# A change to a kernel

A Trainium2 kernel in raw Bass. Each change is traced through the code before it is run; then its result is given, and at the end why.

## The inputs

From the reference program:

~~~python
kernel_name = 'mk_flamingo_gated_d1_seqx_r8_ee8ec2'
~~~

The reference program's inputs, by name, type and shape:

~~~text
x: float32 [32, 128, 128]
ctx_1024: float32 [32, 128, 128]
g_xattn: float32 [1]
g_ffn: float32 [1]
L0_xattn_Wqkv: float32 [128, 384]
L0_xattn_bqkv: float32 [384]
L0_xattn_Wqkv_aux: float32 [128, 384]
L0_xattn_bqkv_aux: float32 [384]
L0_xattn_Wo: float32 [128, 128]
L0_xattn_bo: float32 [128]
L0_xattn_g: float32 [16]
L0_ffn_gate_w: float32 [64, 128]
L0_ffn_gate_bias: float32 [64]
L0_ffn_We_gate: float32 [64, 128, 64]
L0_ffn_We_up: float32 [64, 128, 64]
L0_ffn_We_down: float32 [64, 64, 128]
L0_ffn_Ws_gate: float32 [128, 64]
L0_ffn_Ws_up: float32 [128, 64]
L0_ffn_Ws_down: float32 [64, 128]
~~~

## The kernel

This version passes the check below. Parts that the changes do not touch are left out, as marked.

~~~python
from contextlib import ExitStack
import concourse.bass as bass
from concourse import mybir
F32 = mybir.dt.float32
F32R = mybir.dt.float32r
BF16 = mybir.dt.bfloat16
FP16 = mybir.dt.float16
ALU = mybir.AluOpType
ACT = mybir.ActivationFunctionType
AXX = mybir.AxisListType.X
P = 128
H, DH = 16, 8
# ... lines 13 to 15 left out
ROWS_S = 6 * DH
SHIFT = 60
# ... lines 18 to 28 stand in the diff
ROUNDS = UNITS // 2
E, F = 64, 64
# ... lines 31 to 33 left out
class Map:
    def __init__(self, nc, base, end):
        self.nc, self.at, self.end = nc, base, end
# ... lines 37 to 44 left out
def wait(eng, sem, value):
    if isinstance(value, int) and value <= 0:
        return
    eng.wait_ge(sem, value)
# ... lines 49 to 52 left out
def build(nc, x, ctx, g_xattn, g_ffn, Wqkv, bqkv, Wqkv_aux, bqkv_aux, Wo, bo, g_head,
          gate_w, gate_bias, We_gate, We_up, We_down, Ws_gate, Ws_up, Ws_down, out):
    NB = x.shape[0]
    CH = 2
    TC = CH * P
    base = (nc.sbuf_base + 63) // 64 * 64
    end = nc.sbuf_usable_end
    BODIES = NB // (2 * CH)
    x2d = nc.dram_tensor("x2_scratch", (NB, P, P), F32, kind="Internal").ap()
    q_d = nc.dram_tensor("q_scratch", (NB // CH, PART + 1, P, CH, P), BF16, kind="Internal").ap()
    q0_d = nc.dram_tensor("first_q_scratch", (CH, PART + 1, P, P), BF16, kind="Internal").ap()
    k0_d = nc.dram_tensor("first_k_scratch", (CH, PART + 2, P, 2, P), BF16, kind="Internal").ap()
    k_d = nc.dram_tensor("k_scratch", (NB // CH, PART + 2, P, CH, 2, P), BF16, kind="Internal").ap()
    with ExitStack() as ctx_:
# ... lines 67 to 73 stand in the diff
            names[name] = ctx_.enter_context(nc.semaphore(name))
            return names[name]
# ... lines 76 to 79 left out
        tg_x = keep("tg_x", [P, 1], F32)
        tg_f = keep("tg_f", [P, 1], F32)
        gw_in = keep("gw_in", [E, P], F32)
        gbias = keep("gbias", [P, E], F32)
        xld = keep("xld", [P, 4, P], F32)
        g_in, xl_in = sem("gate_loaded"), sem("x2_loaded_for_norm")
        NEX = E + 2
        NP = NEX // 2
# ... lines 88 to 93 left out
        w_in = [sem(f"{n}_weights_loaded") for n in ("expert", "shared", "last_expert")]
# ... lines 95 to 111 left out
        def _(sp):
# ... lines 113 to 115 left out
        def _(pool):
# ... lines 117 to 119 left out
        def _(act):
            v["experts_act"](act, *v["attention_act"](act))
        @block.vector
        def _(dve):
            v["experts_dve"](dve, *v["attention_dve"](dve))
        @block.tensor
# ... lines 126 to 132 stand in the diff
    ident, ident_bf, tg_x, tg_f = v["ident"], v["ident_bf"], v["tg_x"], v["tg_f"]
    w_raw, w_lo, w_hi, w_in = v["w_raw"], v["w_lo"], v["w_hi"], v["w_in"]
    cw_one = v["cw_one"]
    NEX, NP, gwT, wts_d, cw_in, cwb, GP = (v[n] for n in ("NEX", "NP", "gwT", "wts_d", "cw_in", "cwb", "GP"))
    xhi, xlo = v["xhi0"], v["xlo0"]
    NB, CH, TC = v["NB"], v["CH"], v["TC"]
    gw_in, gbias, xld, g_in, xl_in = v["gw_in"], v["gbias"], v["xld"], v["g_in"], v["xl_in"]
    NC = NB // CH
    BODY = 2 * CH
    LOOPS = NB // BODY
# ... lines 143 to 145 left out
    HH = H // 2
    x2 = [m(f"x2_{i}", [P, CH, P], F32) for i in range(2)]
    late = NC - 3
# ... lines 149 to 172 left out
    xcT_at = m.at
    xcT = [m(f"xcT{i}", [P, 2, TC], F32) for i in range(2)]
    full_q = m_cw("full_q", [P, CH, P], F32)
    full_k = m_cw("full_k", [P, CH, 2, P], F32)
    parts_q = [m_cw(f"parts_q{i}", [P, PART, CH * P], BF16) for i in range(2)]
# ... lines 178 to 184 stand in the diff
    nmaxT = m("nmaxT", [4 * H, P], BF16)
    osb = m("osb", [P, 4, P], F32)
    rden = m("rden", [P, H, 2], F32)
    att = m("att", [P, 2, H, DH], F32)
    attT = m("attT", [P, 2, P], F32)
    wob = attT
# ... lines 191 to 194 left out
    ones = m("ones", [P, P], F32)
# ... lines 196 to 198 left out
    bo_row = m("bo_row", [P, P], F32)
# ... lines 200 to 225 left out
    s_bank, st_bank, o_bank, misc = psum[0:2], psum[2:4], psum[4:6], psum[6:8]
# ... lines 227 to 237 left out
    v_zero = sem("v_cleared")
    tanh_ok = sem("tanh_ready")
    cstep_a, cstep_v = sem("const_step_act"), sem("const_step_dve")
    wo_ok, bo_mm, bo_ok = sem("wo_gated"), sem("bo_projected"), sem("bo_row_ready")
# ... lines 242 to 244 left out
    stats_ok, mv_ok, var_ok, rstd_ok, xn_ok = (sem(n) for n in ("ln_stats", "ln_mv", "ln_var", "ln_rstd", "xn_ready"))
# ... lines 246 to 248 left out
    qk_ev, ka_ev, v_ev = sem("qk_copied"), sem("ka_copied"), sem("v_ready")
# ... lines 250 to 255 left out
    s_mm, mx_ok = sem("scores_for_max"), sem("max_taken")
    nm_neg, nm_hi, nm_ok, nm_mm, nm_ev = (sem(n) for n in (
# ... lines 258 to 263 left out
    at_mm, at_ev, wo_mm = sem("att_transposed"), sem("attT_ready"), sem("wo_done")
# ... lines 265 to 267 left out
    fc_ok, fg_mm, fg_ev = sem("first_consts"), sem("gate_w_transposed"), sem("gate_wT_ready")
    fst_ok, fmv_ok, fvar_ok, frs_ok, fxn_ok = (sem(f"first_{n}") for n in ("stats", "mv", "var", "rstd", "xn"))
    fxt_mm, fhi_ok, fxT_ok, flo_ok = (sem(f"first_{n}") for n in ("x2_transposed", "xhi", "xT", "xlo"))
    flg_mm, fe_ok, fs_ok, frt, frd_ok, frw_ok, fwt_mm = (sem(f"first_{n}") for n in (
# ... lines 272 to 282 left out
    EACH_E = 10
    FIRST_E = E // LOOPS
    LAST_E = E - FIRST_E - EACH_E * (LOOPS - 3)
# ... lines 286 to 292 stand in the diff
    ROUTE_AT = {(2, 1): (0, 1 / 4), (2, 3): (2 / 4, 3 / 4, 1), (2, 4): (2, 3), (2, 5): (4, 5), (2, 6): (6, 7),
                (2, 7): (8,), (3, 3): (9, 10), (3, 4): (11, 12), (3, 5): (13,)}
    STATS_AT = ((2, 7), (3, 3), (3, 5))
# ... lines 296 to 322 left out
    def on_sp(sp):
# ... lines 324 to 341 left out
        def load_stack_q(n):
            s = n % NST
            wait(sp, st_mm, UNITS * CH * (n - NST + 1))
# ... lines 345 to 348 left out
        def load_stack_k(n):
            s = n % NST
            wait(sp, st_mm, UNITS * CH * (n - NST + 1))
# ... lines 352 to 390 left out
        def small_weights(j):
            if j == 0:
                sp.dma_start(gw_in[:], v["gate_w"]).then_inc(g_in, 16)
                sp.dma_start(gbias[:], one(v["gate_bias"]).to_broadcast([P, E])).then_inc(g_in, 16)
            else:
                sp.dma_start(w_raw[:, 0, NP - 1, 0:F], v["Ws_gate"]).then_inc(w_in[1], 16)
                sp.dma_start(w_raw[:, 0, NP - 1, F:P], v["Ws_up"]).then_inc(w_in[1], 16)
                for part in range(2):
                    sp.dma_start(w_raw[part * F:(part + 1) * F, 2, NP - 1, :], v["Ws_down"]).then_inc(w_in[1], 16)
        def store_x2(n, i):
            wait(sp, x2_ok, CH * (n + 1))
            sp.dma_start(x2_v[n], x2[i][:]).then_inc(x2_st[i], 16)
# ... lines 403 to 408 left out
        sp.dma_start(bo_row[:], one(v["bo"]).to_broadcast([P, P])).then_inc(wo_in, 16)
# ... lines 410 to 461 left out
        sp.wait_ge(lo_ok, SPLITS * NC)
        for i in range(2):
            sp.wait_ge(q_st[i], 32 * (NC // 2 - 1 + i))
            sp.wait_ge(k_st[i], 32 * (NC // 2 - 1 + i))
# ... lines 466 to 473 left out
    def on_pool(pool):
# ... lines 475 to 481 left out
        pool.memset(ones[:], 1.0).then_inc(kones_ok, 1)
# ... lines 483 to 488 left out
        def root_and_shift(n):
            wait(pool, mv_ok, n + 1)
# ... lines 491 to 498 left out
        def split(n, half, c):
            e, i = SPLITS * n + half * (c + 1), n % 2
            at = slice(0, TC) if half == 0 else slice(c * TC, (c + 1) * TC)
# ... lines 502 to 504 left out
            wait(pool, (qk_ev, ka_ev)[half], n + 1)
# ... lines 506 to 527 left out
        def clear_shift(b):
            n, c = b // CH, b % CH
            wait(pool, st_mm, UNITS * (b + 1))
# ... lines 531 to 539 left out
        def clear_v(i):
            pool.memset(V[i][:], 0.0).then_inc(v_zero, 1)
            pool.wait_ge(v_zero, 3 * i + 1)
            pool.memset(V[i][:, 0, :, :, DH], 1.0).then_inc(v_zero, 1)
            pool.memset(V[i][:, 1, :, :, 2 * DH + 1], 1.0).then_inc(v_zero, 1)
# ... lines 545 to 554 left out
        for half in range(2):
# ... lines 556 to 558 left out
        for half in range(2):
# ... lines 560 to 573 left out
        def rest_of(q):
            pool.wait_ge(cv_hi, q + 1)
# ... lines 576 to 582 stand in the diff
                if 0 < n and b - 1 + CH * NST < NB:
                    pool.wait_ge(lo_ok, SPLITS * (n + 3))
                    clear_shift(b - 1)
                if n == 0:
                    pool.wait_ge(bo_ok, 1)
                bias_res(n)
                if n == NC - 2:
                    pool.wait_ge(st_mm, UNITS * b)
                    pool.wait_ge(xb_ok, n + 1)
                    pool.memset(f_wT[E:NEX, :], 1.0).then_inc(fc_ok, 1)
                    pool.wait_ge(fc_ok, 3)
                if left == 1 and j == 1:
# ... lines 595 to 607 left out
    def on_act(act):
        gate_side(act, 0)
        act.dma_start(tg_x[:], one(v["g_xattn"]).to_broadcast([P, 1])).then_inc(gate_in, 16)
# ... lines 611 to 615 left out
        act.activation(out_by_width(wqk[:, 0, :]), by_width(wqkv[:, 0, :]), ACT.Copy).then_inc(wqk_ok, 1)
        act.activation(out_by_width(wqk[:, 1, :]), by_width(wqkv[:, 1, :]), ACT.Copy).then_inc(wqk_ok, 1)
        act.activation(out_by_width(wqk[:, 2, :]), by_width(wqkva[:, 1, :]), ACT.Copy).then_inc(wqk_ok, 1)
# ... lines 619 to 628 left out
        def gates():
            act.wait_ge(gate_in, 16 * 6)
            act.activation(ge[:], gc[:], ACT.Exp, scale=-1.0).then_inc(cstep_a, 1)
            act.activation(tg_x[:], tg_x[:], ACT.Tanh).then_inc(tanh_ok, 1)
            act.activation(tg_f[:], tg_f[:], ACT.Tanh).then_inc(tanh_ok, 1)
        def evac_t(n, i):
            wait(act, t_mm, n + 1)
            act.activation(xcT[i][:].rearrange("p a t -> p (a t)"), misc[1][:], ACT.Copy).then_inc(t_ev, 1)
        def copy_qk(n):
            wait(act, qk_mm, n + 1)
            wait(act, lo_ok, SPLITS * n)
            for o, t in ((0, full_q[:]), (1, full_k[:, :, 0, :])):
                ins = act.activation(t, misc[0][:, o * TC:(o + 1) * TC].rearrange("p (c t) -> p c t", c=CH),
                                     ACT.Identity, bias=bcol[:, o:o + 1])
            ins.then_inc(qk_ev, 1)
        def copy_first_ka(n):
            wait(act, ka_mm, n + 1)
            act.activation(full_k[:, :, 1, :], misc[0][:, 0:TC].rearrange("p (c t) -> p c t", c=CH),
                           ACT.Identity, bias=bcol[:, 2:3]).then_inc(ka_ev, 1)
        def copy_v(n, i):
            wait(act, v_mm, n + 1)
            for a in range(2):
                c0 = a * (DH + 1)
                ins = act.activation(V[i][:, a, :, :, c0:c0 + DH],
                                     misc[0][:, a * TC:(a + 1) * TC].rearrange("p (c h d) -> p c h d", h=H, d=DH),
                                     ACT.Copy)
            ins.then_inc(v_ev, 1)
        def shift_rows(b):
            wait(act, nm_ev, b + 1)
            act.dma_start(q_of(b // CH)[SHIFT:SHIFT + 8, :, b % CH, :], nmaxT[:]).then_inc(shift, 16)
        def exps(b, r):
            pair = ROUNDS * b + r
            wait(act, st_mm, 2 * (pair + 1))
            wait(act, pv_ok, 2 * (pair + 1 - RP))
            act.activation(prob[pair % RP][:].rearrange("p u k -> p (u k)"), wide[:], ACT.Exp,
                           scale=scale).then_inc(p_ok, 1)
        def norm(n):
            wait(act, shift_ok, 2 * (n - 2))
            wait(act, t_mm, n)
            for c in range(CH):
                ins = act.activation(xn[:, c, :], xin[n % NX][:, c, :], ACT.Identity, bias=nshift[:, c:c + 1],
                                     scale=rstd[:, c:c + 1])
            ins.then_inc(xn_ok, 1)
        def copy_o(b, par):
            wait(act, pv_ok, UNITS * (b + 1))
            wait(act, ot_mm, b)
            act.activation(osb[:].rearrange("p u q -> p (u q)"), o_bank[par][:], ACT.Copy).then_inc(o_ev, 1)
# ... lines 676 to 682 stand in the diff
            act.wait_ge(fg_mm, 1)
            act.activation(gwT[:], misc[0][:, 0:E], ACT.Copy).then_inc(fg_ev, 1)
        def first_norm(half):
            act.wait_ge(frs_ok, 2)
            for k in range(2 * half, 2 * half + 2):
                ins = act.activation(f_xn[:, k, :], xld[:, k, :], ACT.Identity, bias=f_shift[:, k:k + 1],
                                     scale=f_rstd[:, k:k + 1])
            ins.then_inc(fxn_ok, 1)
        def first_operand():
            act.wait_ge(fxt_mm, 1)
            act.activation(xhi[:], misc[0][:], ACT.Copy).then_inc(fhi_ok, 1)
        def first_xT():
            act.activation(f_xT[:], misc[0][:], ACT.Copy).then_inc(fxT_ok, 1)
        def first_exp():
            act.wait_ge(flg_mm, 1)
            act.activation(f_sig[:].rearrange("p k e -> p (k e)"), misc[1][:, 0:K * E], ACT.Exp,
                           scale=-1.0).then_inc(fe_ok, 1)
        def first_wT():
            act.wait_ge(fwt_mm, 1)
            act.wait_ge(fc_ok, 3)
            act.activation(f_wT[0:E, :], misc[0][0:E, :], ACT.Copy).then_inc(fwt_ev, 1)
# ... lines 704 to 707 left out
        copy_qk(0)
        evac_t(1, 1)
        copy_first_ka(0)
        gates()
        copy_qk(1)
        copy_first_ka(1)
        act.wait_ge(v_zero, 3)
        copy_v(0, 0)
        evac_t(2, 0)
# ... lines 717 to 769 stand in the diff
        body(LOOPS - 1, 0)
        act.wait_ge(warm_ok, 1)
        act.activation(warm[:], zero[:], ACT.Silu).then_inc(warm_ok, 1)
        return copy_o, copy_att
    def on_dve(dve):
        nc.vector.memset(nmax[:], 0.0)
        nc.vector.memset(tick[:], 0.0).then_inc(cstep_v, 1)
        def shift_rows_of_k():
            dve.wait_ge(ident_ok, 1)
            by_source = ident[:, SHIFT:SHIFT + 8].rearrange("p (f a s) -> p a f s", f=2, a=2)
# ... lines 780 to 793 left out
            dve.wait_ge(cstep_v, 3)
            nc.vector.tensor_scalar(gc[:, 0:1], gc[:, 0:1], -1.0, 1.0, ALU.mult, ALU.add).then_inc(cstep_v, 1)
# ... lines 796 to 807 stand in the diff
        def norm_mean(n):
            wait(dve, stats_ok, n + 1)
            wait(dve, xn_ok, n)
            for c in range(CH):
                ins = nc.vector.bn_aggr(mv[:, c, :], stats[:, c, :])
            ins.then_inc(mv_ok, 1)
        def norm_stats(n):
            norm_sums(n)
            norm_mean(n)
            wait(dve, mv_ok, n + 1)
            nc.vector.tensor_scalar(var[:], mv[:, :, 1], EPS, None, ALU.add).then_inc(var_ok, 1)
        def norm(n):
            wait(dve, rstd_ok, n + 1)
            wait(dve, t_mm, n)
            for c in range(CH):
# ... lines 823 to 836 stand in the diff
            wait(dve, t_ev, turned)
            nc.vector.tensor_scalar(neg, mx[par][:], -1.0, None, ALU.mult).then_inc(nm_neg, 1)
            wait(dve, nm_neg, b + 1)
            nc.vector.tensor_copy(nmax[:, 0:4, 0, :], neg).then_inc(nm_hi, 1)
            wait(dve, nm_hi, b + 1)
            nc.vector.tensor_tensor(nmax[:, 0:4, 1, :], neg, nmax[:, 0:4, 0, :], ALU.subtract).then_inc(nm_ok, 1)
        def evac_nmax(b):
            wait(dve, nm_mm, b + 1)
            wait(dve, shift, 16 * b)
            nc.vector.tensor_copy(nmaxT[:], misc[1][0:4 * H, 0:P // 2].bitcast(BF16)).then_inc(nm_ev, 1)
        def copy_ka(n):
            wait(dve, ka_mm, n + 1)
            nc.vector.tensor_scalar(full_k[:, :, 1, :], misc[0][:, 0:TC].rearrange("p (c t) -> p c t", c=CH),
                                    bcol[:, 2:3], None, ALU.add).then_inc(ka_ev, 1)
        def normalise(b, par):
            wait(dve, ot_mm, b + 1)
            wait(dve, at_mm, b)
            o = o_bank[par][:].rearrange("q (h e) -> q h e", e=VW)
            nc.vector.reciprocal(rden[:], o[:, :, DH:2 * DH + 2:DH + 1]).then_inc(rd_ok, 1)
            wait(dve, rd_ok, b + 1)
            nc.vector.tensor_tensor(
                att[:].rearrange("q a h d -> q h a d"),
                o[:, :, 0:2 * (DH + 1)].rearrange("q h (a e) -> q h a e", a=2)[:, :, :, 0:DH],
                rden[:].unsqueeze(3).to_broadcast([P, H, 2, DH]), ALU.mult).then_inc(at_ok, 1)
        def residual(b, n, i, odd):
            wait(dve, wo_mm, b + 1)
# ... lines 863 to 870 stand in the diff
                for k in range(2 * part, 2 * part + 2):
# ... lines 872 to 881 left out
        def first_lo():
            dve.wait_ge(fhi_ok, 1)
            dve.wait_ge(fxT_ok, 1)
            nc.vector.tensor_tensor(xlo[:], misc[0][:], xhi[:].bitcast(F32), ALU.subtract).then_inc(flo_ok, 1)
        def first_route(part):
# ... lines 887 to 890 left out
            if part == 0:
                dve.wait_ge(fe_ok, 1)
# ... lines 893 to 897 left out
            if part == 1:
                dve.wait_ge(fs_ok, 4)
                nc.vector.reciprocal(sig[:, 3 * E:], sig[:, 3 * E:]).then_inc(fs_ok, 1)
# ... lines 901 to 970 left out
            if part == 12:
                done(26)
                nc.vector.tensor_reduce(f_wsum[:], f_wsel[:], AXX, ALU.add).then_inc(frd_ok, 1)
# ... lines 974 to 976 left out
            if part == 13:
# ... lines 978 to 980 left out
                tt(f_wnorm[:], f_wsel[:], f_wsum_p.unsqueeze(2).to_broadcast([P, K, E]), ALU.mult).then_inc(frw_ok, 1)
        def split(n, i, half, c):
            e = SPLITS * n + half * (c + 1)
            at = slice(0, TC) if half == 0 else slice(c * TC, (c + 1) * TC)
# ... lines 985 to 987 left out
            wait(dve, (qk_ev, ka_ev)[half], n + 1)
# ... lines 989 to 1001 left out
        norm(1)
# ... lines 1003 to 1008 left out
        norm(2)
# ... lines 1010 to 1063 stand in the diff
        body(LOOPS - 1, 0)
        return normalise, residual
    def on_pe(pe):
        def transposes(n, i):
            wait(pe, xn_ok, n + 1)
            wait(pe, x_in[n % NX], 32 * (n // NX + 1))
            for c in range(CH):
                nc.tensor.transpose(misc[1][:, c * P:(c + 1) * P], xn[:, c, :], ident[:])
            for c in range(CH):
                ins = nc.tensor.transpose(misc[1][:, TC + c * P:TC + (c + 1) * P], cin[i][:, c, :], ident[:])
            ins.then_inc(t_mm, 1)
        def project_qk(n, i):
            wait(pe, t_ev, n + 1)
            for o in range(2):
                ins = nc.tensor.matmul(misc[0][:, o * TC:(o + 1) * TC], wqk[:, o, :], xcT[i][:, 0, :],
                                       start=True, stop=True)
            ins.then_inc(qk_mm, 1)
        def project_ka(n, i):
            wait(pe, qk_ev, n + 1)
            nc.tensor.matmul(misc[0][:, 0:TC], wqk[:, 2, :], xcT[i][:, 1, :],
                             start=True, stop=True).then_inc(ka_mm, 1)
        def project_v(n, i, a):
            for c in range(CH):
                o = (a * CH + c) * P
                ins = nc.tensor.matmul(misc[0][:, o:o + P], xcT[i][:, a, c * P:(c + 1) * P],
                                       (wqkv, wqkva)[a][:, 2, :], start=True, stop=True)
            if a == 1:
                ins.then_inc(v_mm, 1)
# ... lines 1092 to 1098 stand in the diff
                    wait(pe, stk[h // HH][s], 32 * ((n - 1) // NST + 1 if s else n // NST))
            if u == 0 and j == 0:
                wait(pe, shift_zero, CH if n == NST else b - CH * NST + 1)
            if j == 0:
                wait(pe, mx_ok, UNITS * b + u - 1)
            at = slice(*SCORE_ROWS[h // HH])
            ins = nc.tensor.matmul(s_bank[u % 2][:, j * TC:(j + 1) * TC], q_of(n)[at, h % HH, c, :],
                                   k_of(n)[at, h % HH, c].rearrange("p a t -> p (a t)"), start=True, stop=True)
            if j == 1:
                ins.then_inc(s_mm, 1)
        def shifted(b, u, j):
# ... lines 1110 to 1113 left out
            if j == 0 and u % 2 == 0:
                wait(pe, p_ok, ROUNDS * b + u // 2)
            at = slice(*SHIFTED_ROWS[h // HH])
            ins = nc.tensor.matmul(st_bank[u % 2][:, j * P:(j + 1) * P], k_of(n)[at, h % HH, c, a, :],
                                   q_of(n)[at, h % HH, c, :], start=True, stop=True)
            if j == HPU - 1:
                ins.then_inc(st_mm, 1)
        def weighted(b, par, u, n, i):
# ... lines 1122 to 1132 stand in the diff
        def turn_o(b, par):
            wait(pe, o_ev, b + 1)
            for r in range(4):
                ins = nc.tensor.transpose(o_bank[par][:, r * P:(r + 1) * P], osb[:, r, :], ident[:])
            ins.then_inc(ot_mm, 1)
# ... lines 1138 to 1149 stand in the diff
            wait(pe, nm_ok, b + 1)
            nc.tensor.transpose(misc[1][:, 0:P // 2].bitcast(BF16),
                                nmax[:].rearrange("p e s h -> p (e s h)"), ident_bf[:]).then_inc(nm_mm, 1)
        def first_turn_gate():
            pe.wait_ge(g_in, 32)
            pe.wait_ge(v_ev, NC - 1)
            nc.tensor.transpose(misc[0][:, 0:E], gw_in[:], ident[0:E, 0:E]).then_inc(fg_mm, 1)
        def first_turn_x():
            pe.wait_ge(v_ev, NC)
            pe.wait_ge(fxn_ok, 2)
            for k in range(K):
                ins = nc.tensor.transpose(misc[0][:, k * P:(k + 1) * P], f_xn[:, k, :], ident[:])
            ins.then_inc(fxt_mm, 1)
        def first_logits():
            pe.wait_ge(fxT_ok, 1)
            wait(pe, nm_ev, NB - 1)
            for k in range(K):
                ins = nc.tensor.matmul(misc[1][:, k * E:(k + 1) * E], f_xT[:, k * P:(k + 1) * P], gwT[:],
                                       start=True, stop=True)
            ins.then_inc(flg_mm, 1)
        def first_turn_w():
            pe.wait_ge(flo_ok, 1)
            pe.wait_ge(frw_ok, 1)
            for k in range(K):
                ins = nc.tensor.transpose(misc[0][0:E, k * P:(k + 1) * P], f_wnorm[:, k, :], ident[:])
            ins.then_inc(fwt_mm, 1)
        def bias_of_v():
# ... lines 1177 to 1183 stand in the diff
        pe.wait_ge(wqk_ok, 3)
        project_qk(0, 0)
        transposes(1, 1)
        project_ka(0, 0)
        pe.wait_ge(ka_ev, 1)
        project_qk(1, 1)
        project_ka(1, 1)
        pe.wait_ge(ka_ev, 2)
        project_v(0, 0, 0)
        project_v(0, 0, 1)
        wait(pe, t_ev, 2)
        transposes(2, 0)
        for u in range(UNITS):
            scores(0, u, 0)
            scores(0, u, 1)
# ... lines 1199 to 1283 stand in the diff
                      low_c=f_low_c, low_d=f_low_d, pen_s=f_pen_s, gs=f_gs, gtop=f_gtop, grest=f_grest,
                      masked=f_masked, best=f_best, rep=f_rep, wsum=f_wsum, negm=f_negm, nshift=f_shift)
# ... lines 1286 to 1288 left out
def experts(nc, sem, psum, v):
# ... lines 1290 to 1293 left out
    NEX, NP, NB = v["NEX"], v["NP"], v["NB"]
# ... lines 1295 to 1299 left out
    LOOPS = NCH // 2
    LAG = 4
# ... lines 1302 to 1328 left out
    g_bank, u_bank, y_bank, misc = psum[0:2], [psum[2], psum[3], psum[6]], psum[4:6], psum[7]
# ... lines 1330 to 1341 left out
    st_ok, mv_ok, var_ok, rstd_ok, xn_ok = (sem(f"{n}_2") for n in ("ln_stats", "ln_mv", "ln_var", "ln_rstd", "xn"))
# ... lines 1343 to 1354 left out
    EARLIER, P_STAT = 2, NP - 3
# ... lines 1356 to 1358 left out
    def on_sp(sp):
# ... lines 1360 to 1378 left out
        for i in range(2):
            sp.wait_ge(v["x2_st"][i], 16 * (NB // 4))
        load_res(0)
        def body(g, last):
            for j in range(2):
                c = 2 * g + j
                first = isinstance(c, int) and c == 0
                more = not (last and j == 1)
# ... lines 1387 to 1402 left out
        for half in range(2):
            at = slice(2 * half, 2 * half + 2)
            sp.wait_ge(last_done, half + 1)
            sp.dma_start(out_v[NCH - 1][:, at], osb[1][:, at]).then_inc(o_st[1], 16)
# ... lines 1407 to 1438 left out
    def on_act(act, copy_o, copy_att):
        def norm(c):
            wait(act, rstd_ok, 2 * c)
            wait(act, xt_mm, c - 1)
            for k in range(K):
                ins = act.activation(xn[:, k, :], xld[:, k, :], ACT.Identity, bias=nshift[:, k:k + 1],
                                     scale=rstd[:, k:k + 1])
            ins.then_inc(xn_ok, 1)
        def operands(c, i):
            wait(act, xt_mm, c)
            wait(act, g_mm, NP * (c - 1))
            act.activation(xhi[i][:], misc[:], ACT.Copy).then_inc(xhi_ok, 1)
            wait(act, lg_mm, c - 1)
            act.activation(xT[:], misc[:], ACT.Copy).then_inc(xT_ok, 1)
# ... lines 1453 to 1471 left out
        def hid_hi(n, k):
            at = slice(F if k % NP == NP - 1 else 0, P)
# ... lines 1474 to 1480 left out
        def body(g, last):
            for j in range(2):
                c = 2 * g + j
                first = isinstance(c, int) and c == 0
                more = not (last and j == 1)
                ahead = 0 if first else EARLIER
# ... lines 1487 to 1514 left out
        for half in range(2):
            at = slice(H2 * half, H2 * (half + 1))
            act.activation(ysb[:, at], y_bank[1][:, at], ACT.Copy).then_inc(last_copied, 1)
    def on_dve(dve, normalise, residual):
# ... lines 1519 to 1628 left out
        def act_up(n, k, ups):
            at = slice(F if k % NP == NP - 1 else 0, P)
# ... lines 1631 to 1650 left out
        def body(g, last):
            for j in range(2):
                c = 2 * g + j
                first = isinstance(c, int) and c == 0
                more = not (last and j == 1)
                ahead = 0 if first else EARLIER
# ... lines 1657 to 1674 left out
        for part in range(3):
# ... lines 1676 to 1684 left out
        for half in range(2):
            at = slice(H2 * half, H2 * (half + 1))
# ... lines 1687 to 1690 left out
    def on_pe(pe, turn_o, turn_att, out_proj):
# ... lines 1692 to 1740 left out
        def body(g, last):
            for j in range(2):
                c = 2 * g + j
                first = isinstance(c, int) and c == 0
                more = not (last and j == 1)
                ahead = 0 if first else EARLIER
# ... lines 1747 to 1787 left out
        for half in range(2):
# ... lines 1789 to 1816 left out
~~~

## The check

Each version is built for the chip and then run in the instruction-level simulator with its race detector on. The run must end, and the outputs must be finite and agree with the reference within bounds. A version can fail by a data race, a semaphore race, a deadlock, NaN or inf, wrong values, a read of memory that it has not written, or a refusal by the build. The simulator fills memory that was never written with NaN and refuses most reads of bytes that still belong to an earlier tile.

## Change 1, to the kernel above

~~~diff
--- before.py
+++ after.py
@@ -18,11 +18,10 @@
 PARTS_AT = (0, 68)
 SCORE_ROWS = ((0, ROWS_S), (64, 68 + ROWS_S))
 SHIFTED_ROWS = ((0, 64), (64, 68 + ROWS_S))
-S_HEAD = (10, 12, 14, 0, 2, 4, 6, 8)
+S_HEAD = (8, 10, 12, 14, 0, 2, 4, 6)
 VW = 32
-RP = 2
-LAG = 2
-AHEAD = 7
+VS = 18
+RP = 3
 EPS = 1e-5
 HPU = 4
 UNITS = 2 * H // HPU
@@ -67,7 +66,7 @@
         def banks(first, n):
             own = ctx_.enter_context(nc.psum_tensor(f"bank{first}", [P, 512 * n], F32))
             return [own[:, 512 * i:512 * (i + 1)] for i in range(n)], own
-        (b01, _), (b23, wide), (rest_of_banks, _) = banks(0, 2), banks(2, 2), banks(4, 4)
+        (b01, s_wide), (b23, wide), (rest_of_banks, _) = banks(0, 2), banks(2, 2), banks(4, 4)
         psum = b01 + b23 + rest_of_banks
         names = {}
         def sem(name):
@@ -126,7 +125,7 @@
         def _(pe):
             v["experts_pe"](pe, *v["attention_pe"](pe))
 def attention(nc, sem, m, m_cw, psum, v):
-    wide = v["wide"]
+    wide, s_wide = v["wide"], v["s_wide"]
     x, ctx, x2d, q_d, k_d = v["x"], v["ctx"], v["x2d"], v["q_d"], v["k_d"]
     q0_d, k0_d = v["q0_d"], v["k0_d"]
     tick = v["tick"]
@@ -178,7 +177,7 @@
     parts_k = [m_cw(f"parts_k{i}", [P, PART, 2 * CH * P], BF16) for i in range(2)]
     rest = m("rest", [P, TC], F32)
     mid_at = m.at
-    V = [m(f"V{i}", [P, 2, CH, H, VW], F32) for i in range(2)]
+    V = [m(f"V{i}", [P, 2, CH, H, VS], F32) for i in range(2)]
     prob = [m(f"prob{i}", [P, 2, HPU * P], F32) for i in range(RP)]
     mx = [m(f"mx{i}", [P, 4, HH], F32) for i in range(2)]
     nmax = m("nmax", [P, 8, 2, HH], BF16)
@@ -286,7 +285,7 @@
     wts_v = wts_d.rearrange("c (p two) t -> c two p t", two=2)
     x2_four = x2d.rearrange("(c k) t d -> c t k d", k=K)
     SPLIT_FROM, LIGHT = 2, NC - 3
-    SPLIT_AT = ([(n, c, 0) for n in range(SPLIT_FROM, LIGHT) for c in range(CH)]
+    SPLIT_AT = ([(n, c, 3 * c) for n in range(SPLIT_FROM, LIGHT) for c in range(CH)]
                 + [(n, c, r) for n in (LIGHT, LIGHT + 1) for c, r in ((0, 0), (1, 0), (1, 3))]
                 + [(NC - 1, c, r) for c, r in ((0, 1), (0, 2), (0, 3), (1, 0), (1, 1))])
     assert len(SPLIT_AT) == NP
@@ -576,7 +575,7 @@
             pool.tensor_tensor(pair_lo(q), pair_raw(q), pair_hi(q).bitcast(F32),
                                ALU.subtract).then_inc(cv_lo, 1)
         def weights_done(n):
-            return sum(at[0] <= n for at in SPLIT_AT)
+            return NP if n == NC - 1 else sum(at[:2] <= (n, 0) for at in SPLIT_AT)
         def body(g, left):
             for j in range(2):
                 n, b = 2 * g + j, BODY * g + CH * j
@@ -676,7 +675,7 @@
         def copy_att(b, par):
             wait(act, at_mm, b + 1)
             wait(act, wo_mm, b)
-            act.activation(attT[:].rearrange("p a q -> p (a q)"), o_bank[par][:, 0:2 * P], ACT.Copy).then_inc(at_ev, 1)
+            act.activation(attT[:].rearrange("p a q -> p (a q)"), o_bank[par][:, 2 * P:4 * P], ACT.Copy).then_inc(at_ev, 1)
         def high_of(q):
             act.activation(pair_hi(q), pair_raw(q), ACT.Copy).then_inc(cv_hi, 1)
         def first_gate():
@@ -717,53 +716,65 @@
         clear_last_stack()
         copy_qk(2)
         shift_rows(0)
+        def high_at(n, odd, r):
+            if (n, odd, r) in SPLIT_AT:
+                q = SPLIT_AT.index((n, odd, r))
+                if 2 * q + 1 < E - LAST_E:
+                    act.wait_ge(w_in[0], 16 * 4 * (1 + max(0, -((FIRST_E - 2 * q - 2) // EACH_E))))
+                if q == NP - 1:
+                    act.wait_ge(w_in[1], 16 * 4)
+                if q == (E - LAST_E) // 2:
+                    act.wait_ge(w_in[2], 16 * 4)
+                high_of(q)
         def body(g, left):
             last, before_last = left == 0, left == 1
             for k in range(BODY):
                 b, n, i, odd = BODY * g + k, 2 * g + k // CH, k // CH, k % CH
                 first = b == 0
                 more = not (last and i == 1)
-                for r in range(ROUNDS):
-                    exps(b, r)
-                    if r == 1 and not (last and k == BODY - 1):
-                        shift_rows(b + 1)
-                    if r == 0 and not first:
-                        copy_o(b - 1, 1 - odd)
-                    if (n, odd, r) in SPLIT_AT:
-                        q = SPLIT_AT.index((n, odd, r))
-                        if 2 * q + 1 < E - LAST_E:
-                            act.wait_ge(w_in[0], 16 * 4 * (1 + max(0, -((FIRST_E - 2 * q - 2) // EACH_E))))
-                        if q == NP - 1:
-                            act.wait_ge(w_in[1], 16 * 4)
-                        if q == (E - LAST_E) // 2:
-                            act.wait_ge(w_in[2], 16 * 4)
-                        high_of(q)
-                    if first and r == 1:
-                        norm(3)
-                    if (odd, r) == (0, 3) and more:
-                        if first:
-                            act.wait_ge(v_zero, 6)
-                        copy_v(n + 1, (i + 1) % 2)
-                    if odd and r == 1 and n + 3 < NC:
-                        copy_qk(n + 3)
-                    if r == 2 and not first:
-                        copy_att(b - 1, 1 - odd)
-                    if not odd and r == 2 and n + 3 < NC:
-                        evac_t(n + 3, 1 - i)
-                    if odd and r == 3 and n + 4 < NC:
-                        norm(n + 4)
-                    if before_last and k == 3 and r == 3:
-                        first_gate()
-                    if last and k == 0 and r >= 2:
-                        first_norm(r - 2)
-                    if last and k == 1 and r == 1:
-                        first_operand()
-                    if last and k == 1 and r == 2:
-                        first_xT()
-                    if last and k == 1 and r == 3:
-                        first_exp()
-                    if last and k == 3 and r == 3:
-                        first_wT()
+                ahead = n + 3 < NC
+                exps(b, 0)
+                if odd and ahead:
+                    copy_qk(n + 3)
+                if not odd and b > 1:
+                    copy_att(b - 2, odd)
+                if b < NB - 1:
+                    shift_rows(b + 1)
+                if last and k == 1:
+                    first_operand()
+                    first_xT()
+                high_at(n, odd, 0)
+                exps(b, 1)
+                if first:
+                    norm(3)
+                if odd and b > 1:
+                    copy_att(b - 2, odd)
+                if not first:
+                    copy_o(b - 1, 1 - odd)
+                high_at(n, odd, 1)
+                exps(b, 2)
+                if not odd and ahead:
+                    evac_t(n + 3, 1 - i)
+                if odd and n + 4 < NC:
+                    norm(n + 4)
+                if last and k == 0:
+                    first_norm(0)
+                if last and k == 1:
+                    first_exp()
+                high_at(n, odd, 2)
+                exps(b, 3)
+                if not odd and more:
+                    if first:
+                        act.wait_ge(v_zero, 6)
+                    copy_v(n + 1, (i + 1) % 2)
+                if before_last and k == 3:
+                    first_gate()
+                if last and k == 0:
+                    first_norm(1)
+                high_at(n, odd, 3)
+            if last:
+                copy_att(NB - 2, 0)
+                first_wT()
         for g in range(LOOPS - 2):
             body(g, 2)
         body(LOOPS - 2, 1)
@@ -796,12 +807,13 @@
         def bias_row():
             dve.wait_ge(bo_mm, 1)
             dve.wait_ge(tanh_ok, 2)
-            nc.vector.scalar_tensor_tensor(out=bo_row[:], in0=misc[1][:, 0:P], scalar=1.0, in1=bo_row[:],
+            nc.vector.scalar_tensor_tensor(out=bo_row[:], in0=o_bank[1][:, 0:P], scalar=1.0, in1=bo_row[:],
                                            op0=ALU.mult, op1=ALU.add).then_inc(cstep_v, 1)
             dve.wait_ge(cstep_v, 5)
             nc.vector.tensor_scalar(bo_row[:], bo_row[:], tg_x[:, 0:1], None, ALU.mult).then_inc(bo_ok, 1)
         def norm_sums(n):
             wait(dve, x_in[n % NX], 32 * (n // NX + 1))
+            wait(dve, mv_ok, n)
             for c in range(CH):
                 ins = nc.vector.bn_stats(stats[:, c, :], xin[n % NX][:, c, :])
             ins.then_inc(stats_ok, 1)
@@ -823,14 +835,15 @@
                 ins = nc.vector.tensor_scalar(xn[:, c, :], xin[n % NX][:, c, :], mv[:, c, 0:1], rstd[:, c:c + 1],
                                               ALU.subtract, ALU.mult)
             ins.then_inc(xn_ok, 1)
-        def maxima(b, par, u):
-            wait(dve, s_mm, UNITS * b + u + 1)
-            if u == 0:
+        def maxima(b, par, r):
+            u = 2 * r
+            wait(dve, s_mm, UNITS * b + u + 2)
+            if r == 0:
                 wait(dve, nm_ok, b - 1)
             f, h = S_HEAD[u] // HH, S_HEAD[u] % HH
-            nc.vector.tensor_reduce(mx[par][:, 2 * f:2 * f + 2, h:h + 2].rearrange("p a h -> p h a"),
-                                    s_bank[u % 2][:].rearrange("p (h a k) -> p h a k", h=2, a=2),
-                                    AXX, ALU.max).then_inc(mx_ok, 1)
+            nc.vector.tensor_reduce(mx[par][:, 2 * f:2 * f + 2, h:h + 4].rearrange("p a h -> p h a"),
+                                    s_wide[:].rearrange("p (h a k) -> p h a k", h=4, a=2),
+                                    AXX, ALU.max).then_inc(mx_ok, 2)
         def minus_max(b, par, turned):
             wait(dve, mx_ok, UNITS * (b + 1))
             wait(dve, nm_mm, b)
@@ -863,8 +876,10 @@
             wait(dve, xb_ok, n + 1)
             if not odd:
                 wait(dve, x2_st[i], 8 * (n - i))
-            nc.vector.scalar_tensor_tensor(out=x2[i][:, odd, :], in0=o_bank[odd][:, 0:P], scalar=tg_x[:, 0:1],
+            nc.vector.scalar_tensor_tensor(out=x2[i][:, odd, :], in0=o_bank[odd][:, 3 * P:4 * P], scalar=tg_x[:, 0:1],
                                            in1=xin[n % NX][:, odd, :], op0=ALU.mult, op1=ALU.add).then_inc(x2_ok, 1)
+        def residual_of(b):
+            residual(b, b // CH, b // CH % 2, b % CH)
         def first_stats(part):
             if part < 2:
                 dve.wait_ge(xl_in, 16)
@@ -1010,54 +1025,66 @@
         gate_consts()
         split(1, 1, 1, 0)
         split(1, 1, 1, 1)
-        for u in range(UNITS):
-            maxima(0, 0, u)
+        for r in range(ROUNDS):
+            maxima(0, 0, r)
         minus_max(0, 0, 3)
         evac_nmax(0)
-        for u in range(AHEAD):
-            maxima(1, 1, u)
-            if u == 4:
+        for r in range(ROUNDS):
+            maxima(1, 1, r)
+            if r == 2:
                 copy_ka(2)
+        def stats_and_route(left, k, r):
+            for u in (2 * r, 2 * r + 1):
+                if left == 1 and (k, u) in STATS_AT:
+                    first_stats(STATS_AT.index((k, u)))
+                if left == 0:
+                    if (k, u) == (2, 0):
+                        first_lo()
+                    for part in ROUTE_AT.get((k, u), ()):
+                        first_route(part)
         def body(g, left):
             last = left == 0
             for k in range(BODY):
-                b, n, i, odd = BODY * g + k, 2 * g + k // CH, k // CH, k % CH
+                b, n, odd = BODY * g + k, 2 * g + k // CH, k % CH
                 first = b == 0
                 one_more, two_more = not (last and k == BODY - 1), not (last and k >= BODY - 2)
-                for u in range(UNITS):
-                    if u + AHEAD < UNITS:
-                        if one_more:
-                            maxima(b + 1, 1 - odd, u + AHEAD)
-                    elif two_more:
-                        maxima(b + 2, odd, u + AHEAD - UNITS)
-                    if u == UNITS - AHEAD - 1 and one_more:
-                        if b == NB - 2:
-                            dve.wait_ge(fe_ok, 1)
-                        minus_max(b + 1, 1 - odd, min(n + 3 + odd, NC))
-                    if u == 1 and one_more:
-                        evac_nmax(b + 1)
-                    if u == 1 and first:
-                        norm_sums(3)
-                        norm_mean(3)
-                    if u == 3 and first:
-                        bias_row()
-                    if u == 3 and not first:
-                        normalise(b - 1, 1 - odd)
-                    if u == 5 and odd and n + 3 < NC:
-                        copy_ka(n + 3)
-                    if u == 5 and not odd and n + 4 < NC:
-                        norm_sums(n + 4)
-                    if u == 7 and not first:
-                        residual(b - 1, *((n, i, 0) if odd else (n - 1, 1 - i, 1)))
-                    if u == 7 and not odd and n + 4 < NC:
-                        norm_mean(n + 4)
-                    if left == 1 and (k, u) in STATS_AT:
-                        first_stats(STATS_AT.index((k, u)))
-                    if last and k == 2 and u == 0:
-                        first_lo()
-                    if last and k >= 2:
-                        for part in ROUTE_AT.get((k, u), ()):
-                            first_route(part)
+                if one_more:
+                    if b == NB - 2:
+                        dve.wait_ge(fe_ok, 1)
+                    minus_max(b + 1, 1 - odd, min(n + 3 + odd, NC))
+                if b > 2:
+                    residual_of(b - 3)
+                if two_more:
+                    maxima(b + 2, odd, 0)
+                if one_more:
+                    evac_nmax(b + 1)
+                if first:
+                    norm_sums(3)
+                    norm_mean(3)
+                if not odd and n + 4 < NC:
+                    norm_sums(n + 4)
+                stats_and_route(left, k, 0)
+                if two_more:
+                    maxima(b + 2, odd, 1)
+                if not odd and n + 4 < NC:
+                    norm_mean(n + 4)
+                stats_and_route(left, k, 1)
+                if two_more:
+                    maxima(b + 2, odd, 2)
+                if first:
+                    bias_row()
+                if odd and n + 3 < NC:
+                    copy_ka(n + 3)
+                if not first:
+                    normalise(b - 1, 1 - odd)
+                stats_and_route(left, k, 2)
+                if two_more:
+                    maxima(b + 2, odd, 3)
+                if last and k == BODY - 1:
+                    residual_of(NB - 3)
+                stats_and_route(left, k, 3)
+            if last:
+                residual_of(NB - 2)
         for g in range(LOOPS - 2):
             body(g, 2)
         body(LOOPS - 2, 1)
@@ -1092,7 +1119,7 @@
         def scores(b, u, j):
             n, c, s = b // CH, b % CH, b // CH % NST
             h = S_HEAD[u] + j
-            if (c == 0 or n == 0) and j == 0 and u in (0, 3):
+            if (c == 0 or n == 0) and j == 0 and u in (0, 4):
                 if n == 0:
                     wait(pe, stk0[h // HH][c], 32)
                 else:
@@ -1122,11 +1149,14 @@
             a, h0 = u % 2, (u // 2) * HPU
             if u == 0:
                 wait(pe, v_ev, n + 1)
+                if b == 1:
+                    pe.wait_ge(bo_ok, 1)
+            if u == UNITS - 2:
                 wait(pe, x2_ok, b - 1)
             if u % 2 == 0:
                 wait(pe, p_ok, ROUNDS * b + u // 2 + 1)
             for j in range(HPU):
-                ins = nc.tensor.matmul(o_bank[par][VW * j:VW * (j + 1), (u // 2) * P:(u // 2 + 1) * P],
+                ins = nc.tensor.matmul(o_bank[par][VW * j:VW * j + VS, (u // 2) * P:(u // 2 + 1) * P],
                                        V[i][:, a, par, h0 + j, :], prob[(ROUNDS * b + u // 2) % RP][:, u % 2, j * P:(j + 1) * P],
                                        start=a == 0, stop=a == 1)
             ins.then_inc(pv_ok, 1)
@@ -1138,12 +1168,12 @@
         def turn_att(b, par):
             wait(pe, at_ok, b + 1)
             for a in range(2):
-                ins = nc.tensor.transpose(o_bank[par][:, a * P:(a + 1) * P], att[:, a].rearrange("q h d -> q (h d)"),
+                ins = nc.tensor.transpose(o_bank[par][:, (2 + a) * P:(3 + a) * P], att[:, a].rearrange("q h d -> q (h d)"),
                                           ident[:])
             ins.then_inc(at_mm, 1)
         def out_proj(b, par):
             wait(pe, at_ev, b + 1)
-            o = o_bank[par][:, 0:P]
+            o = o_bank[par][:, 3 * P:4 * P]
             nc.tensor.matmul(o, attT[:, 0, :], wo[:, 0, :], start=True, stop=False)
             nc.tensor.matmul(o, attT[:, 1, :], wo[:, 1, :], start=False, stop=True).then_inc(wo_mm, 1)
         def turn_max(b):
@@ -1177,7 +1207,7 @@
             pe.wait_ge(wo_ok, 4)
             pe.wait_ge(kones_ok, 4)
             for half in range(2):
-                ins = nc.tensor.matmul(misc[1][:, 0:P], ones[:], wob[:, half, :], start=half == 0, stop=half == 1)
+                ins = nc.tensor.matmul(o_bank[1][:, 0:P], ones[:], wob[:, half, :], start=half == 0, stop=half == 1)
             ins.then_inc(bo_mm, 1)
         pe.wait_ge(ident_ok, 1)
         transposes(0, 0)
@@ -1199,85 +1229,79 @@
         pe.wait_ge(v_ev, 1)
         project_qk(2, 0)
         turn_max(0)
-        for u in range(AHEAD):
+        for u in range(UNITS):
             scores(1, u, 0)
             scores(1, u, 1)
             if u == 3:
                 project_ka(2, 0)
+        def score_phase(b, r):
+            for u in (2 * r, 2 * r + 1):
+                ahead = b + 2 < NB
+                shifted(b, u, 0)
+                if ahead:
+                    scores(b + 2, u, 0)
+                shifted(b, u, 1)
+                shifted(b, u, 2)
+                if ahead:
+                    scores(b + 2, u, 1)
+                shifted(b, u, 3)
         def body(g, left):
             last, before_last = left == 0, left == 1
             for k in range(BODY):
                 b, n, i, odd = BODY * g + k, 2 * g + k // CH, k // CH, k % CH
-                first, second = b == 0, b < 2
                 more = not (last and i == 1)
-                one_more, two_more = not (last and k == BODY - 1), not (last and k >= BODY - 2)
-                late = last or (before_last and k == BODY - 1)
-                for r in range(ROUNDS):
-                    for u in (2 * r, 2 * r + 1):
-                        if u + AHEAD < UNITS:
-                            ahead = (b + 1, u + AHEAD) if one_more else None
-                        else:
-                            ahead = (b + 2, u + AHEAD - UNITS) if two_more else None
-                        shifted(b, u, 0)
-                        if ahead:
-                            scores(*ahead, 0)
-                        shifted(b, u, 1)
-                        shifted(b, u, 2)
-                        if ahead:
-                            scores(*ahead, 1)
-                        shifted(b, u, 3)
-                    if r == 1 and late and one_more:
-                        wait(pe, nm_ev, b + 1)
-                        if b == NB - 2:
-                            pe.wait_ge(fe_ok, 1)
-                        turn_max(b + 1)
-                    if r == 1 and not first:
-                        turn_o(b - 1, 1 - odd)
-                    if r == 1 and first:
-                        wait(pe, nm_ev, b + 2)
-                        bias_of_v()
-                    if r == 2 and not odd and n + 3 < NC:
-                        wait(pe, nm_ev, b + 2)
-                        if first:
-                            pe.wait_ge(bo_ok, 1)
-                        transposes(n + 3, 1 - i)
-                    if r == 2 and odd and n + 3 < NC:
-                        project_ka(n + 3, 1 - i)
-                    if r == 2 and not first:
-                        turn_att(b - 1, 1 - odd)
-                    for u in (2 * r, 2 * r + 1):
-                        if u >= LAG:
-                            weighted(b, odd, u - LAG, n, i)
-                        elif not first:
-                            weighted(b - 1, 1 - odd, u + UNITS - LAG, n if odd else n - 1, i if odd else 1 - i)
-                    if r == 0 and odd and n + 3 < NC:
-                        wait(pe, v_ev, n + 2)
-                        project_qk(n + 3, 1 - i)
-                    if (odd, r) == (0, 0) and more:
-                        if last:
-                            pe.wait_ge(fg_ev, 1)
-                        wait(pe, ka_ev, min(n + 3, NC))
-                        project_v(n + 1, (i + 1) % 2, 0)
-                        project_v(n + 1, (i + 1) % 2, 1)
-                    if r == 0 and one_more and not late:
-                        wait(pe, nm_ev, b + 1)
-                        turn_max(b + 1)
-                    if r == 3 and not first:
-                        out_proj(b - 1, 1 - odd)
-                    if before_last and k == 3 and r == 2:
-                        first_turn_gate()
-                    if last and k == 1 and r == 0:
-                        first_turn_x()
-                    if last and k == 1 and r == 3:
-                        first_logits()
-                    if last and k == 3 and r == 3:
-                        first_turn_w()
+                ahead = n + 3 < NC
+                score_phase(b, 0)
+                if b > 1:
+                    turn_att(b - 2, odd)
+                if not odd and more:
+                    if last:
+                        pe.wait_ge(fg_ev, 1)
+                    wait(pe, ka_ev, min(n + 3, NC))
+                    project_v(n + 1, (i + 1) % 2, 0)
+                    project_v(n + 1, (i + 1) % 2, 1)
+                if odd and ahead:
+                    wait(pe, v_ev, n + 2)
+                    project_qk(n + 3, 1 - i)
+                if last and k == 1:
+                    first_turn_x()
+                if b < NB - 1:
+                    wait(pe, nm_ev, b + 1)
+                    turn_max(b + 1)
+                score_phase(b, 1)
+                if b > 0:
+                    for u in (UNITS - 2, UNITS - 1):
+                        weighted(b - 1, 1 - odd, u, (b - 1) // CH, (b - 1) // CH % 2)
+                for u in (0, 1):
+                    weighted(b, odd, u, n, i)
+                score_phase(b, 2)
+                if b > 1:
+                    out_proj(b - 2, odd)
+                if b == 0:
+                    bias_of_v()
+                if not odd and ahead:
+                    wait(pe, nm_ev, b + 2)
+                    transposes(n + 3, 1 - i)
+                if odd and ahead:
+                    project_ka(n + 3, 1 - i)
+                if before_last and k == 3:
+                    first_turn_gate()
+                if last and k == 1:
+                    first_logits()
+                if b > 0:
+                    turn_o(b - 1, 1 - odd)
+                score_phase(b, 3)
+                for u in range(2, UNITS - 2):
+                    weighted(b, odd, u, n, i)
         for g in range(LOOPS - 2):
             body(g, 2)
         body(LOOPS - 2, 1)
         body(LOOPS - 1, 0)
-        for u in range(LAG):
-            weighted(NB - 1, 1, u + UNITS - LAG, NC - 1, 1)
+        turn_att(NB - 2, 0)
+        for u in (UNITS - 2, UNITS - 1):
+            weighted(NB - 1, 1, u, NC - 1, 1)
+        first_turn_w()
+        out_proj(NB - 2, 0)
         return turn_o, turn_att, out_proj
     late_tiles = dict(xn=f_xn, xT=f_xT, wT=f_wT, stats=f_stats, mv=f_mv, var=f_var, rstd=f_rstd, mhalf=f_mhalf,
                       sc_s=f_sc_s, top_s=f_top_s, low_s=f_low_s, low_b=f_low_b, tb_s=f_tb_s, lb_s=f_lb_s,
~~~

### Trace

1. Hunks in order.
 - Constants: `S_HEAD` is rotated, `VS = 18` is new, `RP` goes 2 to 3, and `LAG` and `AHEAD` go.
 - `s_wide` names banks 0 and 1 together.
 - `V` is `VS` wide instead of `VW`.
 - `SPLIT_AT` and `weights_done` move the weight splits.
 - `copy_att` reads `o_bank[par][:, 2P:4P]`.
 - The ACT body is reordered, with `copy_att` one body later.
 - `bias_row` reads `o_bank[1]`, and `norm_sums` gains an `mv_ok` wait.
 - `maxima` handles two units and adds 2 to `mx_ok`.
 - `residual` reads columns 3P:4P, up to three bodies late.
 - The DVE body is reordered.
 - `scores` waits for its stacks at u 0 and 4.
 - `weighted` writes 18 rows per quadrant, and its `x2_ok` wait moves to u=6.
 - `turn_att`, `out_proj` and `bias_of_v` change columns or bank, and the PE body is rebuilt.

2. Head order. r=0 covers u=0,1, heads 8 to 11, so f=1 and h=0:4. r=1 gives h=4:8, r=2 gives f=0, h=0:4, and r=3 gives f=0, h=4:8. The `s_wide` view is 4 heads x 2 x 128 = 1024 columns, which is both banks. The stack changes at u=4, which matches `u in (0, 4)`. This closes.

3. `mx_ok`. After r of block b it is 8b+2r+2. `scores(b, u, 0)` needs 8b+u-1: at u=2 that is 8b+1, met at 8b+2, after both score banks have been read. At u=3 it is 8b+2, the same. `maxima` waits for s_mm 8b+2r+2, so both banks are full. No score write meets the wide read.

4. Space. V has 2 buffers x 2 x 2 x 16 x 14 x 4 B = 7168 B less, and `prob` has 2 x 512 x 4 = 4096 B more. The net is a saving.

5. Does `RP = 3` lock up? `exps(0,3)` is pair 3 and needs pv_ok 2, from `weighted(0,·,0..1)` after phase 1 of body 0. `exps(1,2)` is pair 6 and needs 8, from `weighted(0,·,6..7)` after phase 1 of body 1. PE's phase 2 of body 1 needs p_ok 6, which is `exps(1,1)` (pair 5, pv_ok 6, met at the end of body 0). `exps(1,3)` needs 10, met after phase 1. No cycle.

6. First body, cross-engine order. DVE does `minus_max(1)`, `maxima(2,0,0)` (s_mm 18, from phase 0), then `evac_nmax(1)`, fed by PE's `turn_max(1)` before phase 1. ACT's `shift_rows(1)` needs nm_ev 2 and gets it. `norm(3)` needs the statistics from DVE, issued after `evac_nmax(1)`. `transposes(3,1)` waits for nm_ev 2 and xn_ok 4 after phase 2, and `evac_t(3)` follows. `copy_v(1)` gives v_ev 2, which body 1's `project_qk(3)` waits for. This runs.

7. Bias path. `bias_of_v` writes `o_bank[1][:, 0:P]` in body 0, `bias_row` reads it, and `weighted(1,1,0)` waits for bo_ok 1. The `attT` alias `wob` is overwritten only at b=2. Closed.

8. `V` columns. The ones stand at 8 and 17 and the values at 0:8 and 9:17, so 18 is enough. What of rows 18 to 31 of each quadrant in `o_bank`? `copy_o` still reads `o_bank[par][:]` whole. For b=0 nothing printed writes those rows of bank 4 before `copy_o(0, 0)`; formerly all 32 were written. `turn_o` turns them into columns 18 to 31 of each head, and `normalise` reads only 0:18. The Trainium skill, under PSUM, says inactive partitions of a written quadrant keep their data. So a never-written value may enter `osb`. Whether a left-out line clears the bank cannot be seen. This stays open as a G or E risk.

9. Byte ranges in the output banks. In body b, `turn_att(b-2, odd)` writes 2P:4P, `copy_att(b-2)` reads them, and `out_proj(b-2)` after phase 2 waits for at_ev b-1 and writes 3P:4P. `weighted(b, odd, 4..5)` writes 2P:3P only after that wait. `weighted(b, ·, 6)` writes 3P:4P after x2_ok b-1, which is `residual(b-2)`. By bytes all of it is ordered.

10. The same places by bank. Take b=2, par=0. PE issues `turn_att(0, 0)` after phase 0, then `turn_max(3)`, phase 1, `weighted(1,1,6..7)` and `weighted(2,0,0..1)`, which writes bank 4 columns 0:P. ACT issues `exps(2,0)` and then `copy_att(0, 0)`, which reads bank 4 columns 2P:4P.
 PE's waits before that write are: v_ev, the p_ok value 9 (`exps(2,0)`), nm_ev and nm_ok from DVE, and mx_ok. `exps(2,0)` comes before `copy_att` in ACT's queue, so p_ok 9 does not cover it. at_ev is first waited for in `out_proj(0, 0)`, after phase 2. Nothing orders the write and the read.

11. Is there an indirect order through `nm_ev` or `shift`? `turn_max(3)` waits for nm_ev 3 and nm_ok 4. `evac_nmax(2)`, which gives nm_ev 3, was fed by body 1. The phase 1 shifted rows belong to block 2 and its shift was sent in body 1. Neither passes through body 2's `copy_att`. The pair stays unordered.

12. A second pair: `out_proj(b-2)` ends after phase 2 of body b, and `residual(b-2)` is issued by DVE at the start of body b+1. PE's `weighted(b, odd, 2..5)` writes the same bank at the end of body b, without x2_ok. At b=2, DVE reads bank 4 columns 3P:4P while PE may write columns P:3P. The old text held u=0 with `wait(pe, x2_ok, b - 1)`, which kept the whole bank free; the new text moves it to u=6.

13. What the chip makes of this: the Trainium skill, on PSUM bank collisions, states that a TensorE write with a ScalarE or VectorE access in one bank and quadrant raises an error even at disjoint columns. All four quadrants are shared here.

14. `weights_done(NC-1)` is NP, and the sorted `SPLIT_AT` keeps 3c in order. The tail has `copy_att(NB-2, 0)` and `first_wT`, against PE's `turn_att`, `first_turn_w` and `out_proj`, in an order that matches. No lock is visible.

15. Weighing. No deadlock and no overlap by bytes is found. Two places share an output bank between PE writes and ACT or DVE reads with no ordering, from body 2 on. The never-written rows in `copy_o` come second, since their values reach only unused columns and a left-out line could clear them. The forecast is an unordered access in a PSUM bank.

Verdict before the run: it fails with a data race (chance of passing: 32 in 100).

### Result

The version read memory that it had not written, or went out of bounds.

~~~text
RuntimeError: Attempt to read data for psum tensor bank4 (id: 3) accessed memory that's partially uninitialized
~~~

## Trying a fix

Step 8 found this as its open risk. The message's `bank4` is the tensor made by `banks(4, 4)`, which holds `o_bank`; "partially uninitialized" fits rows 18 to 31 of each quadrant, which `copy_o` reads and the `VS = 18` matmuls never write.

~~~diff
--- before.py
+++ after.py
@@ -1211,4 +1211,7 @@
             ins.then_inc(bo_mm, 1)
         pe.wait_ge(ident_ok, 1)
+        for par in range(2):
+            for r in range(4):
+                nc.tensor.transpose(o_bank[par][:, r * P:(r + 1) * P], ident[:], ident[:])
         transposes(0, 0)
         pe.wait_ge(wqk_ok, 3)
~~~

Eight transposes fill both output banks, all 128 rows and 512 columns, with finite values before `bias_of_v` and `weighted`. PE order and the existing `pv_ok` and `bo_mm` counts cover them, so no semaphore changes. After each first `copy_o`, `turn_o` rewrites the whole bank. The spare rows reach only columns that `normalise` skips. The main risk is the bank sharing of steps 10 and 12, which this failure may have hidden; by bytes it is ordered. Chance of passing: 77 in 100.

The patched version failed with a data race.

~~~text
PsumBankConflict: PSUM bank conflict (core 0): PE WRITE(bank4) and the earlier Activation READ(bank4) both use PSUM bank 4, partitions 0-31, and nothing orders them: the earlier instruction is Activation instruction #52 and engine PE is only synchronized with Activation instructions through #51. Two engines may not access one 2048-byte PSUM bank within the same 32-partition quadrant at the same time, reads included and whether or not their bytes overlap (here partitions 0-127 on Activation and 0-17 on PE): the bank is one single-ported RAM per partition and the hardware does not arbitrate. On trn2 the NEFF runs to completion and NRT reports TRAINIUM_NC_ERROR_TYPE_PSUM_COLLISION (NRT_EXEC_COMPLETED_WITH_ERR, code 1004), a colliding read can return corrupted data and a colliding Activation or DVE write is mostly dropped; measured for every pairing of a PE write, an Activation read or write and a DVE read or write in one block, clean across quadrants and across banks. Order the two with a semaphore wait, or put them on different banks. (neuron-cc's scheduler fences such pairs, in a pass
~~~

### A second try, on top of the first

The uninitialized read is gone; the bank sharing of steps 10 and 12 now shows. PE's write on partitions 0-17 fits `weighted`, whose quadrant 0 takes 18 rows. Activation #52 is likely `copy_att(0, 0)`: it directly follows `exps(2, 0)` in body 2, and `weighted(2, 0, 0, ...)` waits only for `p_ok` 9, so PE knows Activation through #51. The change put this write between `turn_att` and `out_proj`, where `at_ev` is first awaited. The write must wait for `at_ev` b-1. The same slip stands after `out_proj(b-2)`: `weighted(b, ..., 2)` writes while `residual(b-2)` may read, because `x2_ok` was moved to unit 6. That wait belongs at unit 2, the first write to that bank after `out_proj`. The other printed output-bank pairs are ordered through `pv_ok`, `o_ev`, `ot_mm`, `at_ok`, `at_mm`, `at_ev`, `wo_mm`, `bo_mm` and `bo_ok`.

~~~diff
--- before.py
+++ after.py
@@ -1150,7 +1150,8 @@
             if u == 0:
                 wait(pe, v_ev, n + 1)
+                wait(pe, at_ev, b - 1)
                 if b == 1:
                     pe.wait_ge(bo_ok, 1)
-            if u == UNITS - 2:
+            if u == 2:
                 wait(pe, x2_ok, b - 1)
             if u % 2 == 0:
~~~

`copy_att(b-2)` needs at most phase 1 and `turn_att`, both issued before unit 0. `residual(b-2)` comes at the start of DVE body b+1, after `minus_max(b + 2)` while there is one, or follows `normalise` in the last body; what these need comes from PE's phase 3 or earlier, before unit 2. Neither wait closes a cycle in the printed order. Units 6 and 7 stay covered by the earlier wait. What remains is a left-out wait in `bias_res`, or a bank conflict at the handover to the experts. Chance of passing: 77 in 100.

The patched version passed the check.

The run confirms that both stops are gone; neither wait was tested alone, and the patched version was not run on a chip. The patch cures both faults and keeps the change's layout. It gives up the overlap of `weighted(b, ...)` units 0 and 1 with `copy_att(b-2)`, and of units 2 to 5 with `residual(b-2)`. "waits only for `p_ok` 9" is false: that call also waits for `v_ev` 2. "needs at most phase 1 and `turn_att`" is too narrow: for odd b the Activation queue holds `shift_rows(b + 1)` while b < NB - 1, `copy_qk(n + 3)` while `ahead` holds, and `first_operand` in the last body at k == 1 before `copy_att(b - 2, odd)`, so it also needs `turn_max(b + 1)`, `project_qk(n + 3, 1 - i)` and `first_turn_x` there. PE issues all of these before unit 0, so this closes no cycle.

## Why change 1 failed

PSUM that was never written may not be read; this comes from the check. Before the change, the `VW`-wide matmuls filled every partition of a bank before its first `copy_o`. `o_bank[1]` had the same gap at `copy_o(1, 1)`, outside the columns of `bias_of_v`.

The second fault falls under the bank rule of step 13, which holds whether or not the bytes overlap. The old wait for `x2_ok` at unit 0 kept the whole bank free.

Harm on a chip from the unwritten rows is not shown by these runs. They keep old data, and the Trainium skill's TensorE page gives a transpose as `in.T @ identity`; no run here tests a stale NaN row against the zeros of the identity.

The trace in hindsight. Step 8 had the cause of the first stop: "nothing printed writes those rows of bank 4 before `copy_o(0, 0)`". Step 15 ranked it second because the values "reach only unused columns and a left-out line could clear them". The check refuses the read itself, whatever becomes of the value. The old kernel wrote all 32 rows and had no need of a clear. The read is met in body 1, before the pair of step 10 can arise in body 2. The ranking is the error that decided the forecast.

The counts in steps 3, 4, 5 and 10 hold on recount. The list of waits in step 10 is incomplete: in body 2 PE also waits for `at_ok` 1 in `turn_att(0, 0)` and for `ka_ev` before `project_v`. Both are given before `copy_att(0, 0)` and do not cover it, so the conclusion of the step stands. The second run bears out the bank sharing of step 10, with Activation as the reader. The pair of step 12 follows from the printed waits, but no message shows it: the patched version closes it together with the first.

To carry over. When a change narrows the rows that matmuls write in a PSUM bank, compare the rows written with the full extent of the first read of that bank. Rank an uncovered read that occurs on every schedule above an unordered pair that comes later, even if its values are never used, and still mend the later pair.
